# A change to a kernel

A Trainium2 kernel in raw Bass. Each change is traced through the code before it is run; then its result is given, and at the end why.

## The inputs

The reference program's inputs, by name, type and shape:

~~~text
L0_attn_x: float32 [8, 256, 128]
L0_attn_w_qkv: float32 [384, 128]
L0_attn_w_out: float32 [128, 128]
L0_ffn_w_gate_w: float32 [128, 8]
L0_ffn_w_gate_b: float32 [8]
L0_ffn_W1: float32 [8, 128, 32]
L0_ffn_b1: float32 [8, 32]
L0_ffn_W2: float32 [8, 32, 128]
L0_ffn_b2: float32 [8, 128]
L1_attn_w_kv_down: float32 [128, 128]
L1_attn_w_kv_up: float32 [128, 2048]
L1_attn_w_q: float32 [128, 1024]
L1_attn_w_out: float32 [1024, 128]
L1_ffn_w_in: float32 [512, 128]
L1_ffn_w_out: float32 [128, 256]
L1_ffn_w1: float32 [512, 128]
L1_ffn_w2: float32 [8, 128, 256]
L1_ffn_wg: float32 [2, 128]
L1_ffn_we: float32 [8, 128]
L1_ffn_gb: float32 [2]
L1_ffn_eb: float32 [8]
~~~

## The kernel

This version passes the check below. Parts that the changes do not touch are left out, as marked.

~~~python
from contextlib import ExitStack
import concourse.bass as bass
from concourse import mybir
F32 = mybir.dt.float32
F32R = mybir.dt.float32r
BF16 = mybir.dt.bfloat16
ALU = mybir.AluOpType
ACT = mybir.ActivationFunctionType
AX_X = mybir.AxisListType.X
B, S, D = 8, 256, 128
C = S // 128
NT = B * C
LH, LD = 16, 8
E = 8
SUB = 32
K_TOP = S // 2
NH, HD = 16, 64
NP = NH // 2
HID = 256
# ... lines 20 to 30 stand in the diff
        def sem(name):
            return ctx.enter_context(nc.semaphore(name))
        X = sb("X", [128, NT, D])
        wqkv = sb("wqkv", [128, 3 * D])
        wo0 = sb("wo0", [128, D])
        wg0 = sb("wg0", [128, E])
        bg0 = sb("bg0", [128, E])
        w1a = sb("w1a", [128, 2, 128])
# ... lines 39 to 85 stand in the diff
        gm = sb("gm", [128, NT, 1])
        gs = sb("gs", [128, NT, 1])
# ... lines 88 to 96 left out
        x2_hi, x2_lo = sb("x2_hi", [128, B, S], F32R), sb("x2_lo", [128, B, S], F32R)
# ... lines 98 to 115 left out
        acc4 = sums[:, :, 0:512].rearrange("p c (e d) -> p c e d", e=4)
        acc2 = sums[:, :, 512:768].rearrange("p c (e d) -> p c e d", e=2)
# ... lines 118 to 126 stand in the diff
            a_o a_ot a_to a_x a_ls a_v a_vs a3_va a3_rs a3_vec a3_xn a3_xT a3_hi a3_xs a3_lo a3_lg a3_lgs
# ... lines 128 to 131 left out
        def wait_apart(eng, *waits):
            values = []
            for _, value in waits:
                if not isinstance(value, int):
                    own = eng.alloc_register(f"apart{len(apart_regs)}")
                    apart_regs.append(own)
                    eng.reg_mov(own, value)
                    value = own
                values.append(value)
            eng.wait_ge(s["ld_x"], 16)
            for (name, _), value in zip(waits, values):
                eng.wait_ge(s[name], value)
        def chain(eng, name, base=0):
            count = [0]
            def link(ins, start=None, apart=False):
                count[0] += 1
                ins.then_inc(s[name], 1)
                value = (0 if start is None else start) + base + count[0]
                if apart:
                    wait_apart(eng, (name, value))
# ... lines 152 to 171 stand in the diff
            return min(n, most) if isinstance(n, int) else n
        def mm3(pe, dst, w, m, start=True, stop=True, skip=False):
# ... lines 174 to 202 stand in the diff
            with sp.Fori(0, B) as b:
                sp.wait_ge(s["f_y"], b + 1)
                sp.dma_start(out[:, b, :, :], X[:, :, :].rearrange("p (b c) d -> p b c d", c=C)[:, b, :, :]).then_inc(s["out_done"], 16)
            sp.wait_ge(s["out_done"], 16 * B)
        Xb = X[:, :, :].rearrange("p (b c) d -> p b c d", c=C)
        gcb = gc[:, :, :].rearrange("p (b c) e -> p b c e", c=C)
# ... lines 209 to 237 stand in the diff
                pool.wait_ge(s["s3_o"], b + 1)
                root("s3", b + 1)
            pool.wait_ge(s["s3_h"], B)
            pool.memset(v65[:, :, :, :, HD:HD + 1], 1.0).then_inc(s["ones"], 1)
            def causal_zeros(k, p, b):
# ... lines 243 to 249 left out
            def next_latents(k, p, b):
# ... lines 251 to 253 left out
            def root3(k, p, b):
                if p == NP - 1:
# ... lines 256 to 262 stand in the diff
                    pool.wait_ge(s["f_pr"], 2 * n + 2)
                    pool.tensor_tensor(acc4[:, c], prod[:, c, 0:4, :], prod[:, c, 4:8, :], ALU.add).then_inc(s["f_ad"], 1)
                    pool.wait_ge(s["f_ad"], 2 * n + 1)
                    pool.tensor_tensor(acc2[:, c], acc4[:, c, 0:2, :], acc4[:, c, 2:4, :], ALU.add).then_inc(s["f_ad"], 1)
                    pool.wait_ge(s["f_ad"], 2 * n + 2)
# ... lines 268 to 288 stand in the diff
            with act.Fori(0, B) as b:
# ... lines 290 to 294 left out
                act.copy(x2_hi[:, b, :], PS[:, 3, 0:S]).then_inc(s["s3_hi"], 1)
                act.wait_ge(s["s3_lat"], b + 1)
                act.copy(lat_hi[:, b, :], PS[:, 4, 0:S]).then_inc(s["s3_lhi"], 1)
            act.wait_ge(s["ones"], 2)
            def high_parts(k, p, b):
# ... lines 300 to 302 left out
                for h in range(2):
                    for half in range(2):
                        last = act.activation(qq2[64 * half:64 * half + 64, p % 4, h, :], PS[64 * h:64 * h + 64, 0, 0:S], ACT.Copy,
                                              scale=float(HD) ** -0.5)
# ... lines 307 to 309 left out
            def maxima(k, p, b):
# ... lines 311 to 315 left out
            def exps(k, p, b):
# ... lines 317 to 327 left out
            def next_values(k, p, b):
                if not (isinstance(b, int) and b + 1 >= B):
                    keep_values(b + 1, p)
            def turned3(k, p, b):
                if p == NP - 1:
# ... lines 333 to 335 left out
                    act.copy(xT[:], PS[:, 6, 0:S]).then_inc(s["a3_xs"], 1)
                    act.copy(x3_hi[:, b, :], PS[:, 6, 0:S]).then_inc(s["a3_hi"], 1)
            def logits3(k, p, b):
                if p == NP - 1:
                    act.wait_ge(s["a3_lg"], b + 1)
                    lg = PS[:, 6, 0:C * 10].rearrange("p (c e) -> p c e", c=C)
                    act.copy(gateb[:, b, :, :], lg[:, :, 2:10])
# ... lines 343 to 349 stand in the diff
            act.activation(gd[:], ga[:], ACT.Exp).then_inc(s["s5g_e2"], 1)
            def gated(b, par):
# ... lines 352 to 354 left out
                act.activation(th, PS[:, 0:2, :].rearrange("p n (m t) -> p (n m) t", m=2), ACT.Tanh, scale=0.5).then_inc(s["f_th"], 1)
# ... lines 356 to 358 left out
                act.copy(hT_hi[:, par], hg).then_inc(s["f_ghi"], 1)
            gated(0, 0)
            gated(1, 1)
            with act.Fori(1, B // 2) as i:
                gated(2 * i, 0)
# ... lines 364 to 371 stand in the diff
                link(last, start, apart=True)
# ... lines 373 to 379 stand in the diff
                    last = v.tensor_scalar(xn[:, c, :], Xb[:, b, c, :], mv[:, c, 0:1], rstd[:, c:c + 1],
                                           ALU.subtract, ALU.mult)
                return last
# ... lines 383 to 419 stand in the diff
            wideE = [128, NT, E]
# ... lines 421 to 431 left out
            v.tensor_tensor(ga[:], gate[:], over(gm), ALU.subtract).then_inc(s["s2_d"], 1)
# ... lines 433 to 455 left out
            with v.Fori(0, B) as b:
                link, count = chain(v, "s3_vec")
                st = b * V3
# ... lines 459 to 477 left out
            def row_max(k, p, b):
# ... lines 479 to 483 left out
            def normalise(k, p, b):
# ... lines 485 to 492 left out
            def turned_y(k, p, b):
# ... lines 494 to 499 left out
                v.tensor_tensor(y_lo[:], ps, y_hi[:].bitcast(F32), ALU.subtract).then_inc(s["a_ylo"], 1)
            def output(k, p, b):
                if p == NP - 1:
                    v.wait_ge(s["a_o"], k + 1)
                    v.tensor_copy(oT[:], PS[:, 7, 0:S]).then_inc(s["a_ot"], 1)
            def residual(k, p, b):
                if p == NP - 1:
                    v.wait_ge(s["a_to"], b + 1)
                    v.tensor_tensor(Xb[:, b, :, :], Xb[:, b, :, :], PS[:, 7, S:2 * S].rearrange("p (c d) -> p c d", c=C), ALU.add).then_inc(s["a_x"], 1)
            def norm3(k, p, b):
                if p == NP - 1:
                    link, count = chain(v, "a3_vec")
                    wait_apart(v, ("a_x", b + 1))
                    moments(b, link, b * 2, "a3")
            def apply3(k, p, b):
                if p == NP - 1:
                    normalised(b, "a3", b + 1).then_inc(s["a3_xn"], 1)
            def low3(k, p, b):
# ... lines 518 to 524 stand in the diff
            link(v.tensor_tensor(gate[:], gate[:], bg1[:, None, 2:10].broadcast_to(wideE), ALU.add))
            link(v.tensor_reduce(gm[:], gc[:, :, 0:2], AX_X, ALU.max))
            link(v.memset(ga[:], 0.0))
            v.tensor_tensor(ga[:, :, 0:2], gc[:, :, 0:2], gm[:].broadcast_to([128, NT, 2]), ALU.subtract).then_inc(s["s5g_d"], 1)
# ... lines 529 to 575 left out
            def final(b):
# ... lines 577 to 580 left out
                v.tensor_tensor(Xb[:, b, :, :], Xb[:, b, :, :], acc1, ALU.add).then_inc(s["f_y"], 1)
            def ffn(b, par, more=True):
# ... lines 583 to 594 left out
            with v.Fori(0, B // 2 - 1) as i:
                ffn(2 * i + 1, 1)
                ffn(2 * i + 2, 0)
# ... lines 598 to 662 stand in the diff
                    last = pe.matmul(PS[:, 0, S * half:S * half + S], w1a[:, half, :], x1T[:, b, :], start=True, stop=True)
# ... lines 664 to 675 left out
                pe.wait_ge(s["s3_xn"], b + 1)
# ... lines 677 to 683 stand in the diff
                    pe.wait_ge(s["a_exp"], k - 1)
# ... lines 685 to 690 left out
            def turn_y(k, p, b):
                pe.wait_ge(s["a_yn"], k + 1)
                pe.wait_ge(s["a_vs"], upto(k + 5 + NV, B * NV))
# ... lines 694 to 701 left out
            def project(k, p, b):
# ... lines 703 to 707 left out
            def attend(k, p, b):
# ... lines 709 to 712 left out
                for c in range(C):
                    for h in range(2):
                        dst = PS[:, 5, 65 * (2 * c + h):65 * (2 * c + h) + 65]
# ... lines 716 to 719 left out
            def scores(k, p, b):
# ... lines 721 to 723 left out
                for h in range(2):
                    for c in range(C):
# ... lines 726 to 728 left out
                        last = pe.matmul(PS[:, 1 + h, 256 * c:256 * c + 128], identb[:], maskneg[:], start=False, stop=True,
                                         skip_group_check=True)
                last.then_inc(s["a_s"], 1)
            def values(b, g, *read):
                pe.wait_ge(s["a_ls"], b + 1)
                if read:
                    pe.wait_ge(s[read[0]], read[1])
                t, w = slice(128 * (g % 2), 128 * (g % 2) + 128), slice(S * (g // 2), S * (g // 2) + S)
                mm3(pe, PS[:, 6, 0:S], (ls_hi[:, t], ls_lo[:, t]), (wv_hi[:, w], wv_lo[:, w])).then_inc(s["a_v"], 1)
            def next_values(k, p, b, early=True):
                if early == (p > 0) and not (isinstance(b, int) and b + 1 >= B):
                    values(b + 1, p, *(("a_ylo", k - 4) if from_(k, 5) else ("a_vs", NV + k)))
            def first_values(k, p, b):
                next_values(k, p, b, early=False)
            def scores_t(k, p, b):
# ... lines 744 to 746 left out
                for h in range(2):
                    pe.matmul(PS[:, 3 + h, 0:384], sel2r[:, h, :], negc[:, p % 2, :], start=True, stop=False, skip_group_check=True)
                    for c in range(C):
                        t, kt = slice(128 * c, S), slice(128 * c, 128 * c + 128)
                        dst = PS[:, 3 + h, 256 * c:256 + 128 * c]
# ... lines 752 to 754 left out
            def add_output(k, p, b):
# ... lines 756 to 761 left out
            def turn_output(k, p, b):
                if p == NP - 1:
                    pe.wait_ge(s["a_ot"], b + 1)
                    for c in range(C):
                        last = pe.transpose(PS[:, 7, S + 128 * c:S + 128 * c + 128], oT[:, 128 * c:128 * c + 128], ident[:])
                    last.then_inc(s["a_to"], 1)
            def turn3(k, p, b):
                if p == NP - 1:
                    pe.wait_ge(s["a3_xn"], b + 1)
                    pe.wait_ge(s["a_vs"], upto(k + 10 + NV, B * NV))
                    pe.wait_ge(s["a_ylo"], upto(k + 5, NK))
                    transposes(6, xn, "a3_xT")
            def logits3(k, p, b):
                if p == NP - 1:
                    pe.wait_ge(s["a3_xs"], b + 1)
                    pe.wait_ge(s["a_vs"], upto(k + 11 + NV, B * NV))
                    pe.wait_ge(s["a3_lo"], b + 1)
                    pe.wait_ge(s["a_ylo"], upto(k + 6, NK))
                    for c in range(C):
                        last = pe.matmul(PS[:, 6, 10 * c:10 * c + 10], xT[:, 128 * c:128 * c + 128], wg1[:], start=True, stop=True)
# ... lines 782 to 789 stand in the diff
                if from_(b, 1):
# ... lines 791 to 823 left out
            with pe.Fori(0, B // 2 - 1) as i:
                hidden(2 * i + 2, 0)
                outputs(2 * i + 1, 1)
# ... lines 827 to 835 stand in the diff
    import concourse.bacc as _bacc
    from concourse.bass_utils import run_bass_kernel_spmd as _run
    i = {k: np.asarray(a) for k, a in inputs.items()}
    HDIM = NH * HD
    p = np.arange(128)
    j = np.arange(128)
    a = {
        "x": i["L0_attn_x"].reshape(NT, 128, D).transpose(1, 0, 2),
        "wqkv0": i["L0_attn_w_qkv"].T, "wout0": i["L0_attn_w_out"].T,
        "wgate0": i["L0_ffn_w_gate_w"], "bgate0": np.broadcast_to(i["L0_ffn_w_gate_b"], (128, E)),
        "w1_0": i["L0_ffn_W1"].reshape(2, 4, D, SUB).transpose(2, 0, 1, 3).reshape(128, 2, 128),
# ... lines 847 to 867 stand in the diff
    }
# ... lines 869 to 878 left out
~~~

## The check

Each version is built for the chip and then run in the instruction-level simulator with its race detector on. The run must end, and the outputs must be finite and agree with the reference within bounds. A version can fail by a data race, a semaphore race, a deadlock, NaN or inf, wrong values, a read of memory that it has not written, or a refusal by the build. The simulator fills memory that was never written with NaN and refuses most reads of bytes that still belong to an earlier tile. The race detector takes semaphore waits and drains, with what follows from them, as order. Queue order serves between TensorE's matmuls and transposes, except in the row-tile case below; on another engine it does not order a compute instruction's write after an earlier compute instruction's read, whatever the distance. It also counts as data races, when nothing orders them, two engines on one PSUM bank and 32-partition quadrant, reads included; two matmuls from different row tiles of one tiling mode into one bank and quadrant; and two Pool instructions in which different Q7 cores both read or both write the same 16 partitions, the cores being counted from each operand's start partition. A wait on an engine's compute instruction covers its earlier compute instructions. Most reads of SBUF or PSUM bytes last written under another tensor's name are refused, padding included.

## Change 1, to the kernel above

~~~diff
--- before.py
+++ after.py
@@ -20,11 +20,13 @@
 LN_EPS = 1e-5
 EPS = 1e-6
 NV = 4 * C
+KV = LH * (LD + 1) * LD
+CUTS = dict(down=128, kup=NH * HD, vup=NH * HD, q=NH * HD, out=NP * D, hid=1024, exp=2048, ffn=256)
+CHUNK = sum(CUTS.values()) // NT
 NK = B * NP
 LAST_LAG = 10
-def build(nc, x_in, wqkv0, wout0, wgate0, bgate0, w1_0, b1_0, w2_0, b2_0, wdown, wkup, wvup, wq1, wout1,
-          win1, w1_1, wff1, wexp1, wgate1, bgate1, c_ident, c_identb, c_causal, c_maskneg, c_mask4,
-          c_block, c_expand, c_sel2, c_desc, out):
+def build(nc, x_in, wqkv0, wout0, wgate0, bgate0, w1_0, b1_0, w2_0, b2_0, wcut, wgate1, bgate1,
+          c_ident, c_identb, c_causal, c_maskneg, c_expand, c_sel2, c_desc, out):
     with ExitStack() as ctx:
         def sb(name, shape, dt=F32):
             return ctx.enter_context(nc.sbuf_tensor(name, shape, dt))
@@ -39,47 +41,46 @@
         b1a = sb("b1a", [128, 2])
         w2a = sb("w2a", [128, 2, D])
         b2a = sb("b2a", [E, D])
-        wstage = sb("wstage", [128, 2, 1024])
-        wd_hi, wd_lo = sb("wd_hi", [128, 128], F32R), sb("wd_lo", [128, 128], F32R)
-        wk_hi, wk_lo = sb("wk_hi", [128, 1024], F32R), sb("wk_lo", [128, 1024], F32R)
-        wv_hi, wv_lo = sb("wv_hi", [128, 1024], F32R), sb("wv_lo", [128, 1024], F32R)
-        wq_hi, wq_lo = sb("wq_hi", [128, 1024], F32R), sb("wq_lo", [128, 1024], F32R)
-        wo_hi, wo_lo = sb("wo_hi", [128, 1024], F32R), sb("wo_lo", [128, 1024], F32R)
-        wh_hi, wh_lo = sb("wh_hi", [128, 1024], F32R), sb("wh_lo", [128, 1024], F32R)
-        we_hi, we_lo = sb("we_hi", [128, 2048], F32R), sb("we_lo", [128, 2048], F32R)
-        wf_hi, wf_lo = sb("wf_hi", [128, 256], F32R), sb("wf_lo", [128, 256], F32R)
+        wstage = sb("wstage", [128, 2, CHUNK])
+        whi, wlo = (sb(n, [128, NT * CHUNK], F32R) for n in ("whi", "wlo"))
+        at, parts = 0, {}
+        for name, cols in CUTS.items():
+            parts[name] = (whi[:, at:at + cols], wlo[:, at:at + cols])
+            at += cols
+        whic, wloc = (w[:, :].rearrange("p (k c) -> p k c", k=NT) for w in (whi, wlo))
+        (wd_hi, wd_lo), (wk_hi, wk_lo), (wv_hi, wv_lo), (wq_hi, wq_lo) = (parts[n] for n in ("down", "kup", "vup", "q"))
+        (wo_hi, wo_lo), (wh_hi, wh_lo), (we_hi, we_lo), (wf_hi, wf_lo) = (parts[n] for n in ("out", "hid", "exp", "ffn"))
         wg1 = sb("wg1", [128, 10])
         bg1 = sb("bg1", [128, 10])
         ident = sb("ident", [128, 128])
         identb = sb("identb", [128, 128], BF16)
         causal = sb("causal", [128, 128])
         maskneg = sb("maskneg", [128, 128], BF16)
-        mask4 = sb("mask4", [128, 4])
-        block9 = sb("block9", [128, LH, LD + 1])
+        ones = sb("ones", [128, 128])
         expand = sb("expand", [E, 2, 128], BF16)
         sel2 = sb("sel2", [2, 2, 128])
         sel2r = sb("sel2r", [2, 2, 128], F32R)
         desc = sb("desc", [128, E])
-        stats = sb("stats", [128, C, 6])
-        mv = sb("mv", [128, C, 2])
-        veps = sb("veps", [128, C])
-        rstd = sb("rstd", [128, C])
-        neghalf = sb("neghalf", [128, C])
+        stats = sb("stats", [128, NT, 6])
+        mv = sb("mv", [128, NT, 2])
+        veps = sb("veps", [128, NT])
+        rstd = sb("rstd", [128, NT])
+        neghalf = sb("neghalf", [128, NT])
         xn = sb("xn", [128, C, D])
         xT = sb("xT", [128, S])
-        qkm = sb("qkm", [128, 2, S])
-        qk = sb("qk", [128, 2, S])
-        v9 = sb("v9", [128, C, LH, LD + 1])
+        oT = sb("oT", [128, S])
+        early = sb("early", [128, 2 * C * NH * (HD + 1)])
         mid = sb("mid", [128, 2 * 2 * 512])
-        qblk = mid[:, 0:4 * S].rearrange("p (j t) -> p j t", j=4)
-        k0 = sb("k0", [128, 128])
-        state = sb("state", [128, LH, LD + 1])
-        early = sb("early", [128, 2 * C * NH * (HD + 1)])
-        sm = early[:, B * S:B * S + LH * 128].rearrange("p (h t) -> p h t", h=LH)
-        den0 = sb("den0", [128, LH, 1])
-        rden0 = sb("rden0", [128, LH, 1])
+        xna = mid[:, :].rearrange("p (n d) -> p n d", n=NT)
+        kv = early[:, 0:3 * KV].rearrange("p (n a) -> p n a", n=3)
+        qk = early[:, 3 * KV:3 * KV + C * 2 * D].rearrange("p (c a) -> p c a", c=C)
+        nd = early[:, 3 * KV + C * 2 * D:3 * KV + C * 2 * D + KV // LD]
+        v9 = sb("v9", [128, C, LD + 1, LH])
+        neg = sb("neg", [128, 2 * D])
+        ex = sb("ex", [128, C, 2 * D])
+        mul = sb("mul", [128, KV])
+        den0 = sb("den0", [128, LH])
         o0 = sb("o0", [128, C, D])
-        oT = sb("oT", [128, S])
         x1T = early[:, 0:B * S].rearrange("p (b t) -> p b t", b=B)
         gate = sb("gate", [128, NT, E])
         ga, gb_, gc, gd = (sb(f"g{i}", [128, NT, E]) for i in range(4))
@@ -118,9 +119,9 @@
         acc1 = sums[:, :, 768:896]
         PS = ctx.enter_context(nc.psum_tensor("PS", [128, 8, 512], F32))
         block = ctx.enter_context(nc.Block())
-        names = """ld_x ld_c1 ld_w0 ld_w1 ld_st0 ld_st1 st_free ones w_split w_hi out_done
-            s1_va s1_rs s3_va s3_rs nh s1_xn s1_xT s1_xTs s1_qk s1_v s1_min s1_exp s1_phi s1_vs s1_blk s1_kT s1_k0 s1_st s1_stm
-            s1_sc s1_sm s1_pv s1_o s1_oT s1_oTs s1_pr s1_xn1 s1_x1T s1_x1s s1_lg s1_lgs s1_vec
+        names = """ld_x ld_w0 ld_w1 ld_st0 ld_st1 ones w_split w_hi out_done
+            s1_va s1_rs s3_va s3_rs nh s1_xn s1_xT s1_xTs s1_qkv s1_rel s1_exp s1_vs s1_phi s1_kv s1_pre s1_mul
+            s1_red s1_o s1_oT s1_oTs s1_pr s1_res s1_x1T s1_x1s s1_lg s1_lgs s1_vec
             s2_vec s2_d s2_e s2_rt s2_rT s2_rTs s2_sel s2_dma
             s3_selc s3_h s3_g s3_m s3_hm s3_o s3_xn s3_xT s3_hi s3_lo s3_lat s3_lhi s3_llo s3_vec
             a_proj a_hi a_lo a_s a_max a_c a_cs a_st a_exp a_msk a_y a_rec a_yn a_yT a_yhi a_ylo
@@ -152,20 +153,28 @@
                 else:
                     eng.wait_ge(s[name], value)
             return link, count
-        def pipeline(eng, stages):
-            def steps(b, count=NP):
+        def pipeline(eng, stages, per, total, peel, tail, last):
+            def steps(b, count=per):
                 for p in range(count):
                     for lag, stage in stages:
-                        k = NP * b + (p - lag)
-                        if isinstance(k, int) and not 0 <= k < NK:
+                        k = per * b + (p - lag)
+                        if isinstance(k, int) and not 0 <= k < total:
                             continue
-                        stage(k, (p - lag) % NP, b + (p - lag) // NP)
-            steps(0)
-            steps(1)
-            with eng.Fori(2, B - 1) as b:
+                        stage(k, (p - lag) % per, b + (p - lag) // per)
+            blocks = total // per
+            for b in range(peel):
                 steps(b)
-            steps(B - 1)
-            steps(B, LAST_LAG)
+            with eng.Fori(peel, blocks - tail) as b:
+                steps(b)
+            for b in range(blocks - tail, blocks):
+                steps(b)
+            steps(blocks, last)
+        def tiles(eng, stages):
+            pipeline(eng, stages, C, NT, 3, 1, 4)
+        def pairs(eng, stages):
+            pipeline(eng, stages, NP, NK, 2, 1, LAST_LAG)
+        def sequences(eng, stages):
+            pipeline(eng, stages, 2, B, 2, 0, 1)
         def from_(k, n):
             return not isinstance(k, int) or k >= n
         def upto(n, most):
@@ -174,29 +183,25 @@
             pe.matmul(dst, w[0], m[1], start=start, stop=False, skip_group_check=skip)
             pe.matmul(dst, w[1], m[0], start=False, stop=False, skip_group_check=skip)
             return pe.matmul(dst, w[0], m[0], start=False, stop=stop, skip_group_check=skip)
-        def c1024(w):
-            return w
-        cut = [(wdown, wd_hi[:], wd_lo[:], 128), (wkup, wk_hi[:], wk_lo[:], 1024),
-               (wvup, wv_hi[:], wv_lo[:], 1024), (wq1, wq_hi[:], wq_lo[:], 1024),
-               (wout1, wo_hi[:], wo_lo[:], 1024), (win1, wh_hi[:, 0:512], wh_lo[:, 0:512], 512),
-               (w1_1, wh_hi[:, 512:1024], wh_lo[:, 512:1024], 512),
-               (wexp1[:, 0:1024], we_hi[:, 0:1024], we_lo[:, 0:1024], 1024),
-               (wexp1[:, 1024:2048], we_hi[:, 1024:2048], we_lo[:, 1024:2048], 1024),
-               (wff1, wf_hi[:], wf_lo[:], 256)]
         @block.sync
         def _(sp):
-            sp.dma_start(X[:], x_in).then_inc(s["ld_x"], 16)
-            for dst, src in ((ident, c_ident), (wqkv, wqkv0), (mask4, c_mask4), (causal, c_causal),
-                             (block9, c_block), (wo0, wout0), (wg0, wgate0)):
+            for n in range(4):
+                sp.dma_start(X[:, 4 * n:4 * n + 4, :], x_in[:, 4 * n:4 * n + 4, :]).then_inc(s["ld_x"], 16)
+                if n == 0:
+                    for dst, src in ((ident, c_ident), (wqkv, wqkv0)):
+                        sp.dma_start(dst[:], src).then_inc(s["ld_w0"], 16)
+            for dst, src in ((causal, c_causal), (wo0, wout0), (wg0, wgate0)):
                 sp.dma_start(dst[:], src).then_inc(s["ld_w0"], 16)
+            for n in range(2):
+                sp.dma_start(wstage[:, n, :], wcut[:, n, :]).then_inc(s[f"ld_st{n}"], 16)
             for dst, src in ((bg0, bgate0), (w1a, w1_0), (b1a, b1_0), (w2a, w2_0), (b2a, b2_0),
                              (expand, c_expand), (identb, c_identb), (maskneg, c_maskneg),
                              (sel2, c_sel2), (desc, c_desc), (wg1, wgate1), (bg1, bgate1)):
                 sp.dma_start(dst[:], src).then_inc(s["ld_w1"], 16)
-            for n, (src, _, _, cols) in enumerate(cut):
-                if n >= 2:
-                    sp.wait_ge(s["w_split"], n - 1)
-                sp.dma_start(wstage[:, n % 2, 0:cols], src).then_inc(s[f"ld_st{n % 2}"], 16)
+            with sp.Fori(1, B) as b:
+                for c in range(C):
+                    sp.wait_ge(s["w_split"], C * b + (c - 1))
+                    sp.dma_start(wstage[:, c, :], wcut[:, C * b + c, :]).then_inc(s[f"ld_st{c}"], 16)
             sp.wait_ge(s["s2_sel"], 1)
             for b in range(B):
                 sp.dma_start(sele[:, b, :], selb[E * b:E * b + E, :]).then_inc(s["s2_dma"], 16)
@@ -209,29 +214,33 @@
         gateb = gate[:, :, :].rearrange("p (b c) e -> p b c e", c=C)
         @block.gpsimd
         def _(pool):
-            pool.memset(v9[:, :, :, LD:LD + 1], 1.0).then_inc(s["ones"], 1)
+            pool.memset(v9[:, :, LD, :], 1.0)
+            pool.memset(ones[:], 1.0).then_inc(s["ones"], 1)
             pool.memset(neghalf[:], -0.5).then_inc(s["nh"], 1)
             pool.wait_ge(s["nh"], 1)
-            def root(stage, n):
+            def root(stage, n, tiles=C):
                 pool.wait_ge(s[stage + "_va"], n)
-                pool.tensor_tensor(rstd[:], veps[:], neghalf[:], ALU.pow).then_inc(s[stage + "_rs"], 1)
-            def split(n):
-                _, hi, lo, cols = cut[n]
-                pool.wait_ge(s[f"ld_st{n % 2}"], 16 * (n // 2 + 1))
-                pool.tensor_copy(hi, wstage[:, n % 2, 0:cols]).then_inc(s["w_hi"], 1)
-                pool.wait_ge(s["w_hi"], n + 1)
-                pool.tensor_tensor(lo, wstage[:, n % 2, 0:cols], hi.bitcast(F32), ALU.subtract).then_inc(s["w_split"], 1)
-            pool.wait_ge(s["ld_w0"], 16 * 7)
-            with pool.Fori(0, B) as b:
-                root("s1", 2 * b + 1)
-                pool.wait_ge(s["s1_phi"], b + 1)
-                pool.tensor_tensor(qblk, qk[:, 0:1, :].broadcast_to([128, 4, S]),
-                                   mask4[:, :, None].broadcast_to([128, 4, S]), ALU.mult).then_inc(s["s1_blk"], 1)
-                root("s1", 2 * b + 2)
-            for n in range(len(cut)):
-                split(n)
+                pool.tensor_tensor(rstd[:, 0:tiles], veps[:, 0:tiles], neghalf[:, 0:tiles], ALU.pow).then_inc(s[stage + "_rs"], 1)
+            def key_values(k, c, b):
+                if c == 0 and from_(k, 4):
+                    pool.wait_ge(s["s1_pre"], k - 2)
+                if c == 1 and from_(k, 2):
+                    pool.wait_ge(s["s1_pre"], k - 1)
+                pool.wait_ge(s["s1_vs"], k + 1)
+                pool.wait_ge(s["s1_phi"], k + 1)
+                slot = kv[:, b % 2, :] if c == 0 else kv[:, 2, :]
+                pool.tensor_tensor(slot.rearrange("p (e h d) -> p e h d", e=LD + 1, h=LH),
+                                   v9[:, c, :, :][:, :, :, None].broadcast_to([128, LD + 1, LH, LD]),
+                                   qk[:, c, D:2 * D].rearrange("p (h d) -> p h d", h=LH)[:, None, :, :].broadcast_to([128, LD + 1, LH, LD]),
+                                   ALU.mult).then_inc(s["s1_kv"], 1)
+            def cut_low(k, c, b):
+                pool.wait_ge(s["w_hi"], k + 1)
+                pool.tensor_tensor(wloc[:, k, :], wstage[:, c, :], whic[:, k, :].bitcast(F32), ALU.subtract).then_inc(s["w_split"], 1)
+            root("s1", 1, NT)
+            tiles(pool, ((1, key_values), (1, cut_low)))
+            root("s1", 2, NT)
             pool.wait_ge(s["ld_w1"], 16 * 12)
-            pool.tensor_copy(sel2r[:], sel2[:]).then_inc(s["w_hi"], 1)
+            pool.tensor_copy(sel2r[:], sel2[:]).then_inc(s["w_split"], 1)
             pool.wait_ge(s["s2_dma"], 16 * B)
             with pool.Fori(0, B) as b:
                 pool.tensor_copy(selc[:], sele[:, b, :]).then_inc(s["s3_selc"], 1)
@@ -256,7 +265,7 @@
                     root("a3", b + 1)
             pool.wait_ge(s["s3_llo"], B)
             latents(0)
-            pipeline(pool, ((0, next_latents), (3, causal_zeros), (7, root3)))
+            pairs(pool, ((0, next_latents), (3, causal_zeros), (7, root3)))
             with pool.Fori(0, B) as b:
                 for c in range(C):
                     n = C * b + c
@@ -268,21 +277,42 @@
                     pool.tensor_tensor(acc1[:, c], acc2[:, c, 0, :], acc2[:, c, 1, :], ALU.add).then_inc(s["f_s1"], 1)
         @block.scalar
         def _(act):
+            def turned_output(k, c, b):
+                act.wait_ge(s["s1_oT"], k + 1)
+                act.wait_ge(s["s1_xT"], upto(k + 5, NT))
+                if from_(k, 2):
+                    act.wait_ge(s["s1_pr"], k - 1)
+                act.copy(oT[:, 128 * c:128 * c + 128], PS[:, 6, 128:256]).then_inc(s["s1_oTs"], 1)
+            def turned_tokens(k, c, b):
+                act.wait_ge(s["s1_xT"], k + 1)
+                if from_(k, 2):
+                    act.wait_ge(s["s1_qkv"], k - 1)
+                act.copy(xT[:, 128 * c:128 * c + 128], PS[:, 6, 0:128]).then_inc(s["s1_xTs"], 1)
+            def exponentials(k, c, b):
+                act.wait_ge(s["s1_qkv"], k + 1)
+                act.activation(neg[:], PS[:, 7, 0:2 * D], ACT.Relu, scale=-1.0).then_inc(s["s1_rel"], 1)
+                if from_(k, 2):
+                    act.wait_ge(s["s1_kv"], k - 1)
+                act.copy(v9[:, c, 0:LD, :], PS[:, 7, 2 * D:3 * D].rearrange("p (h e) -> p e h", h=LH)).then_inc(s["s1_vs"], 1)
+                if from_(k, 2):
+                    act.wait_ge(s["s1_phi"], k - 1)
+                act.wait_ge(s["s1_rel"], k + 1)
+                act.activation(ex[:, c, :], neg[:], ACT.Exp, scale=-1.0).then_inc(s["s1_exp"], 1)
+            def cut_high(k, c, b):
+                act.wait_ge(s[f"ld_st{c}"], 16 * (b + 1))
+                act.copy(whic[:, k, :], wstage[:, c, :]).then_inc(s["w_hi"], 1)
             act.wait_ge(s["ones"], 1)
-            with act.Fori(0, B) as b:
-                act.wait_ge(s["s1_xT"], b + 1)
-                act.copy(xT[:], PS[:, 0, 0:S]).then_inc(s["s1_xTs"], 1)
-                act.wait_ge(s["s1_v"], b + 1)
-                act.copy(v9[:, :, :, 0:LD], PS[:, 2, 0:S].rearrange("p (c h d) -> p c h d", c=C, h=LH)).then_inc(s["s1_vs"], 1)
-                act.wait_ge(s["s1_min"], b + 1)
-                act.activation(qkm[:], qkm[:], ACT.Exp).then_inc(s["s1_exp"], 1)
-                act.wait_ge(s["s1_kT"], b + 1)
-                act.copy(k0[:], PS[:, 2, 0:128]).then_inc(s["s1_k0"], 1)
-                act.wait_ge(s["s1_oT"], b + 1)
-                act.copy(oT[:], PS[:, 0, 0:S]).then_inc(s["s1_oTs"], 1)
+            tiles(act, ((4, turned_output), (0, turned_tokens), (1, exponentials), (1, cut_high)))
+            def turned1(b, par, _):
                 act.wait_ge(s["s1_x1T"], b + 1)
-                act.copy(xT[:], PS[:, 0, 0:S]).then_inc(s["s1_x1s"], 1)
-                act.copy(x1T[:, b, :], PS[:, 0, 0:S]).then_inc(s["s1_x1s"], 1)
+                if from_(b, 2):
+                    act.wait_ge(s["s1_lg"], b - 1)
+                act.copy((xT, oT)[par][:], PS[:, par, 0:S]).then_inc(s["s1_x1s"], 1)
+                act.copy(x1T[:, b, :], PS[:, par, 0:S]).then_inc(s["s1_x1s"], 1)
+            def logits1(b, par, _):
+                act.wait_ge(s["s1_lg"], b + 1)
+                act.copy(gateb[:, b, :, :], PS[:, 2 + par, 0:C * E].rearrange("p (c e) -> p c e", c=C)).then_inc(s["s1_lgs"], 1)
+            sequences(act, ((0, turned1), (1, logits1)))
             act.wait_ge(s["s2_d"], 1)
             act.activation(gb_[:], ga[:], ACT.Exp).then_inc(s["s2_e"], 1)
             act.wait_ge(s["ld_w1"], 16 * 12)
@@ -343,7 +373,7 @@
                     act.copy(gcb[:, b, :, 0:2], lg[:, :, 0:2]).then_inc(s["a3_lgs"], 1)
             for g in range(NV):
                 keep_values(0, g)
-            pipeline(act, ((0, high_parts), (2, maxima), (0, next_values), (9, turned3), (10, logits3), (3, exps)))
+            pairs(act, ((0, high_parts), (2, maxima), (0, next_values), (9, turned3), (10, logits3), (3, exps)))
             act.wait_ge(s["s5g_d"], 1)
             act.activation(gb_[:], ga[:], ACT.Exp).then_inc(s["s5g_e"], 1)
             act.wait_ge(s["s5g_d"], 2)
@@ -364,8 +394,22 @@
                 gated(2 * i + 1, 1)
         @block.vector
         def _(v):
-            v.wait_ge(s["ld_x"], 16)
-            v.wait_ge(s["ld_w0"], 16 * 7)
+            def normalise_all(n, x_ready):
+                for k in range(NT):
+                    if x_ready:
+                        x_ready(k)
+                    last = v.bn_stats(stats[:, k, :], X[:, k, :])
+                last.then_inc(s["s1_vec"], 1)
+                v.wait_ge(s["s1_vec"], 2 * n - 1)
+                for k in range(NT):
+                    last = v.bn_aggr(mv[:, k, :], stats[:, k, :])
+                last.then_inc(s["s1_vec"], 1)
+                v.wait_ge(s["s1_vec"], 2 * n)
+                v.tensor_scalar(veps[:], mv[:, :, 1], LN_EPS, None, ALU.add).then_inc(s["s1_va"], 1)
+                v.wait_ge(s["s1_rs"], n)
+                for k in range(NT):
+                    v.tensor_scalar(xna[:, k, :], X[:, k, :], mv[:, k, 0:1], rstd[:, k:k + 1],
+                                    ALU.subtract, ALU.mult).then_inc(s["s1_xn"], 1)
             def moments(b, link, start, stage):
                 for c in range(C):
                     last = v.bn_stats(stats[:, c, :], Xb[:, b, c, :])
@@ -373,7 +417,7 @@
                 for c in range(C):
                     last = v.bn_aggr(mv[:, c, :], stats[:, c, :])
                 link(last, start)
-                v.tensor_scalar(veps[:], mv[:, :, 1], LN_EPS, None, ALU.add).then_inc(s[stage + "_va"], 1)
+                v.tensor_scalar(veps[:, 0:C], mv[:, 0:C, 1], LN_EPS, None, ALU.add).then_inc(s[stage + "_va"], 1)
             def normalised(b, stage, n):
                 v.wait_ge(s[stage + "_rs"], n)
                 for c in range(C):
@@ -383,37 +427,40 @@
             def layernorm(b, link, start, stage, n):
                 moments(b, link, start, stage)
                 return normalised(b, stage, n)
-            V1 = 9
-            with v.Fori(0, B) as b:
-                link, count = chain(v, "s1_vec")
-                st = b * V1
-                layernorm(b, link, st, "s1", 2 * b + 1).then_inc(s["s1_xn"], 1)
-                v.wait_ge(s["s1_qk"], b + 1)
-                v.tensor_scalar(qkm[:], PS[:, 1, :].rearrange("p (n t) -> p n t", n=2), 0.0, None, ALU.min).then_inc(s["s1_min"], 1)
-                v.wait_ge(s["s1_exp"], b + 1)
-                v.scalar_tensor_tensor(out=qk[:], in0=PS[:, 1, :].rearrange("p (n t) -> p n t", n=2), scalar=0.0,
-                                       in1=qkm[:], op0=ALU.max, op1=ALU.add).then_inc(s["s1_phi"], 1)
-                v.wait_ge(s["s1_st"], b + 1)
-                v.tensor_tensor(state[:], PS[:, 2, 128:272].rearrange("p (h d) -> p h d", h=LH), block9[:], ALU.mult).then_inc(s["s1_stm"], 1)
-                for c in range(C):
-                    v.wait_ge(s["s1_sc"], b * C + c + 1)
-                    if c:
-                        v.wait_ge(s["s1_pv"], b * C + c)
-                    v.tensor_tensor(sm, PS[:, 3:7, :].rearrange("p g (j t) -> p (g j) t", j=4),
-                                    causal[:, None, :].broadcast_to([128, LH, 128]), ALU.mult).then_inc(s["s1_sm"], 1)
-                    v.wait_ge(s["s1_pv"], b * C + c + 1)
-                    pv = PS[:, 7, 0:144].rearrange("p (h d) -> p h d", h=LH)
-                    link(v.tensor_scalar(den0[:], pv[:, :, LD:LD + 1], EPS, None, ALU.max), st)
-                    link(v.reciprocal(rden0[:], den0[:]), st)
-                    v.tensor_tensor(o0[:, c, :].rearrange("p (h d) -> p h d", h=LH), pv[:, :, 0:LD],
-                                    rden0[:].broadcast_to([128, LH, LD]), ALU.mult).then_inc(s["s1_o"], 1)
-                v.wait_ge(s["s1_pr"], b + 1)
-                link(v.tensor_tensor(Xb[:, b, :, :], Xb[:, b, :, :], PS[:, 1, 0:S].rearrange("p (c d) -> p c d", c=C), ALU.add), st, apart=True)
-                layernorm(b, link, st, "s1", 2 * b + 2).then_inc(s["s1_xn1"], 1)
-                wait_apart(v, ("s1_lg", b + 1))
-                v.tensor_copy(gateb[:, b, :, :], PS[:, 7, 256:256 + C * E].rearrange("p (c e) -> p c e", c=C)).then_inc(s["s1_lgs"], 1)
-                N1 = count[0]
-            assert N1 == V1, N1
+            def part_ready(k):
+                if k % 4 == 0:
+                    v.wait_ge(s["ld_x"], 16 * (k // 4 + 1))
+            normalise_all(1, part_ready)
+            def features(k, c, b):
+                if from_(k, 2):
+                    v.wait_ge(s["s1_kv"], k - 1)
+                v.wait_ge(s["s1_exp"], k + 1)
+                v.scalar_tensor_tensor(out=qk[:, c, :], in0=PS[:, 7, 0:2 * D], scalar=0.0,
+                                       in1=ex[:, c, :], op0=ALU.max, op1=ALU.add).then_inc(s["s1_phi"], 1)
+            def times_queries(k, c, b):
+                v.wait_ge(s["s1_pre"], k + 1)
+                v.tensor_tensor(mul[:].rearrange("p (g e a) -> p g e a", g=3, e=3),
+                                PS[:, 3 * c:3 * c + 3, 0:3 * D].rearrange("p g (e a) -> p g e a", e=3),
+                                qk[:, c, 0:D][:, None, None, :].broadcast_to([128, 3, 3, D]), ALU.mult).then_inc(s["s1_mul"], 1)
+            def attention(k, c, b):
+                v.wait_ge(s["s1_mul"], k + 1)
+                v.tensor_reduce(nd, mul[:].rearrange("p (n d) -> p n d", d=LD), AX_X, ALU.add).then_inc(s["s1_red"], 1)
+                v.wait_ge(s["s1_red"], 3 * k + 1)
+                v.tensor_scalar(den0[:], nd[:, LH * LD:LH * LD + LH], EPS, None, ALU.max).then_inc(s["s1_red"], 1)
+                v.wait_ge(s["s1_red"], 3 * k + 2)
+                v.reciprocal(den0[:], den0[:]).then_inc(s["s1_red"], 1)
+                v.wait_ge(s["s1_red"], 3 * k + 3)
+                if from_(k, 2):
+                    v.wait_ge(s["s1_oT"], k - 1)
+                v.tensor_tensor(o0[:, c, :].rearrange("p (h e) -> p e h", h=LH),
+                                nd[:, 0:LH * LD].rearrange("p (e h) -> p e h", e=LD),
+                                den0[:][:, None, :].broadcast_to([128, LD, LH]), ALU.mult).then_inc(s["s1_o"], 1)
+            def residual1(k, c, b):
+                v.wait_ge(s["s1_pr"], k + 1)
+                v.tensor_tensor(X[:, k, :], X[:, k, :], PS[:, 3 * c + 2, 3 * D:4 * D], ALU.add).then_inc(s["s1_res"], 1)
+            tiles(v, ((3, times_queries), (4, residual1), (1, features), (3, attention)))
+            v.wait_ge(s["s1_res"], NT)
+            normalise_all(2, None)
             link, _ = chain(v, "s2_vec")
             v.wait_ge(s["s1_lgs"], B)
             v.wait_ge(s["ld_w1"], 16 * 12)
@@ -518,7 +565,7 @@
                 if p == NP - 1:
                     v.wait_ge(s["a3_hi"], b + 1)
                     v.tensor_tensor(x3_lo[:, b, :], PS[:, 6, 0:S], x3_hi[:, b, :].bitcast(F32), ALU.subtract).then_inc(s["a3_lo"], 1)
-            pipeline(v, ((5, turned_y), (6, output), (0, low_parts), (1, row_max), (9, low3), (4, normalise), (6, residual), (7, norm3), (8, apply3)))
+            pairs(v, ((5, turned_y), (6, output), (0, low_parts), (1, row_max), (9, low3), (4, normalise), (6, residual), (7, norm3), (8, apply3)))
             v.wait_ge(s["a3_lgs"], B)
             link, _ = chain(v, "s5g_vec")
             link(v.tensor_tensor(gc[:, :, 0:2], gc[:, :, 0:2], bg1[:, None, 0:2].broadcast_to([128, NT, 2]), ALU.add))
@@ -598,65 +645,69 @@
             ffn(B - 1, 1, more=False)
         @block.tensor
         def _(pe):
-            pe.wait_ge(s["ld_w0"], 16 * 7)
             def transposes(bank, src, sem_name):
                 for c in range(C):
                     last = pe.transpose(PS[:, bank, 128 * c:128 * c + 128], src[:, c, :], ident[:])
                 last.then_inc(s[sem_name], 1)
-            with pe.Fori(0, B) as b:
-                pe.wait_ge(s["s1_xn"], b + 1)
-                transposes(0, xn, "s1_xT")
-                pe.wait_ge(s["s1_xTs"], b + 1)
-                for n in range(2):
-                    last = pe.matmul(PS[:, 1, S * n:S * n + S], wqkv[:, D * n:D * n + D], xT[:], start=True, stop=True)
-                last.then_inc(s["s1_qk"], 1)
-                for c in range(C):
-                    last = pe.matmul(PS[:, 2, 128 * c:128 * c + 128], xT[:, 128 * c:128 * c + 128], wqkv[:, 2 * D:3 * D],
-                                     start=True, stop=True)
-                last.then_inc(s["s1_v"], 1)
-                pe.wait_ge(s["s1_phi"], b + 1)
-                pe.wait_ge(s["s1_vs"], b + 1)
-                pe.transpose(PS[:, 2, 0:128], qk[:, 1, 0:128], ident[:]).then_inc(s["s1_kT"], 1)
-                pe.wait_ge(s["s1_k0"], b + 1)
-                pe.matmul(PS[:, 2, 128:272], k0[:], v9[:, 0, :, :].rearrange("p h d -> p (h d)"), start=True, stop=True).then_inc(s["s1_st"], 1)
-                pe.wait_ge(s["s1_blk"], b + 1)
-                for c in range(C):
-                    if c:
-                        pe.wait_ge(s["s1_sm"], b * C + c)
-                    for g in range(4):
-                        last = pe.matmul(PS[:, 3 + g, :].rearrange("p (j t) -> p j t", j=4),
-                                         qk[32 * g:32 * g + 32, 1, 128 * c:128 * c + 128],
-                                         qblk[32 * g:32 * g + 32, :, 128 * c:128 * c + 128], start=True, stop=True)
-                    last.then_inc(s["s1_sc"], 1)
-                    pe.wait_ge(s["s1_sm"], b * C + c + 1)
-                    if c:
-                        pe.wait_ge(s["s1_o"], b * C + c)
-                        pe.wait_ge(s["s1_stm"], b + 1)
-                        pe.matmul(PS[:, 7, 0:144], qk[:, 0, 128:256], state[:].rearrange("p h d -> p (h d)"),
-                                  start=True, stop=False, skip_group_check=True)
-                    for h in range(LH):
-                        last = pe.matmul(PS[:, 7, 9 * h:9 * h + 9], sm[:, h, :], v9[:, c, h, :], start=(c == 0), stop=True,
-                                         skip_group_check=True)
-                    last.then_inc(s["s1_pv"], 1)
-                pe.wait_ge(s["s1_o"], C * b + C)
-                transposes(0, o0, "s1_oT")
-                pe.wait_ge(s["s1_oTs"], b + 1)
-                for c in range(C):
-                    last = pe.matmul(PS[:, 1, 128 * c:128 * c + 128], oT[:, 128 * c:128 * c + 128], wo0[:], start=True, stop=True)
-                last.then_inc(s["s1_pr"], 1)
-                pe.wait_ge(s["s1_xn1"], b + 1)
-                transposes(0, xn, "s1_x1T")
-                pe.wait_ge(s["s1_x1s"], 2 * b + 2)
-                for c in range(C):
-                    last = pe.matmul(PS[:, 7, 256 + E * c:256 + E * c + E], xT[:, 128 * c:128 * c + 128], wg0[:], start=True, stop=True)
+            def turn_output(k, c, b):
+                pe.wait_ge(s["s1_o"], k + 1)
+                pe.wait_ge(s["s1_xTs"], upto(k + 4, NT))
+                if from_(k, 1):
+                    pe.wait_ge(s["s1_oTs"], k)
+                pe.transpose(PS[:, 6, 128:256], o0[:, c, :], ident[:]).then_inc(s["s1_oT"], 1)
+            def turn_tokens(k, c, b):
+                pe.wait_ge(s["s1_xn"], k + 1)
+                if from_(k, 1):
+                    pe.wait_ge(s["s1_xTs"], k)
+                if from_(k, 5):
+                    pe.wait_ge(s["s1_oTs"], k - 4)
+                pe.transpose(PS[:, 6, 0:128], xna[:, k, :], ident[:]).then_inc(s["s1_xT"], 1)
+            def project1(k, c, b):
+                pe.wait_ge(s["s1_xTs"], k + 1)
+                if from_(k, 1):
+                    pe.wait_ge(s["s1_phi"], k)
+                pe.matmul(PS[:, 7, 0:3 * D], xT[:, 128 * c:128 * c + 128], wqkv[:], start=True, stop=True).then_inc(s["s1_qkv"], 1)
+            def project_output(k, c, b):
+                pe.wait_ge(s["s1_oTs"], k + 1)
+                pe.matmul(PS[:, 3 * c + 2, 3 * D:4 * D], oT[:, 128 * c:128 * c + 128], wo0[:], start=True, stop=True).then_inc(s["s1_pr"], 1)
+            def states(k, c, b):
+                pe.wait_ge(s["s1_kv"], k + 1)
+                if from_(k, 2):
+                    pe.wait_ge(s["s1_mul"], k - 1)
+                for g in range(3):
+                    if g == 2 and from_(k, 2):
+                        pe.wait_ge(s["s1_res"], k - 1)
+                    w, dst = slice(3 * D * g, 3 * D * g + 3 * D), PS[:, 3 * c + g, 0:3 * D]
+                    if c == 0:
+                        last = pe.matmul(dst, causal[:], kv[:, b % 2, w], start=True, stop=True)
+                    else:
+                        pe.matmul(dst, causal[:], kv[:, 2, w], start=True, stop=False)
+                        last = pe.matmul(dst, ones[:], kv[:, b % 2, w], start=False, stop=True)
+                last.then_inc(s["s1_pre"], 1)
+            pe.wait_ge(s["ld_w0"], 16 * 5)
+            pe.wait_ge(s["ones"], 1)
+            tiles(pe, ((4, turn_output), (0, turn_tokens), (1, project1), (4, project_output), (2, states)))
+            def turn1(b, par, _):
+                pe.wait_ge(s["s1_xn"], NT + C * b + C)
+                if from_(b, 2):
+                    pe.wait_ge(s["s1_x1s"], 2 * b - 2)
+                for c in range(C):
+                    last = pe.transpose(PS[:, par, 128 * c:128 * c + 128], xna[:, C * b + c, :], ident[:])
+                last.then_inc(s["s1_x1T"], 1)
+            def logits1(b, par, _):
+                pe.wait_ge(s["s1_x1s"], 2 * b + 1)
+                if from_(b, 2):
+                    pe.wait_ge(s["s1_lgs"], b - 1)
+                for c in range(C):
+                    last = pe.matmul(PS[:, 2 + par, E * c:E * c + E], (xT, oT)[par][:, 128 * c:128 * c + 128], wg0[:], start=True, stop=True)
                 last.then_inc(s["s1_lg"], 1)
+            sequences(pe, ((0, turn1), (1, logits1)))
             pe.wait_ge(s["s2_rt"], 1)
             for c in range(C):
                 last = pe.transpose(PS[0:B * E, 0, 128 * c:128 * c + 128], route[:, c, :, :].rearrange("p b e -> p (b e)"), ident[:])
             last.then_inc(s["s2_rT"], 1)
             pe.wait_ge(s["ld_w1"], 16 * 12)
-            pe.wait_ge(s["w_split"], len(cut))
-            pe.wait_ge(s["w_hi"], len(cut) + 1)
+            pe.wait_ge(s["w_split"], NT + 1)
             pe.wait_ge(s["s2_dma"], 16 * B)
             with pe.Fori(0, B) as b:
                 for half in range(2):
@@ -677,7 +728,7 @@
                 transposes(3, xn, "s3_xT")
                 pe.wait_ge(s["s3_hi"], b + 1)
                 pe.wait_ge(s["s3_lo"], b + 1)
-                mm3(pe, PS[:, 4, 0:S], (wd_hi[:], wd_lo[:]), (x2_hi[:, b, :], x2_lo[:, b, :])).then_inc(s["s3_lat"], 1)
+                mm3(pe, PS[:, 4, 0:S], (wd_hi, wd_lo), (x2_hi[:, b, :], x2_lo[:, b, :])).then_inc(s["s3_lat"], 1)
                 pe.wait_ge(s["s3_llo"], b + 1)
             def turn_max(k, p, b):
                 if from_(k, 2):
@@ -782,8 +833,8 @@
                     last.then_inc(s["a3_lg"], 1)
             for g in range(NV):
                 values(0, g, *(("a_vs", g) if g else ()))
-            pipeline(pe, ((0, project), (5, turn_y), (1, scores), (2, turn_max), (0, next_values), (4, attend), (0, first_values), (9, turn3),
-                          (10, logits3), (6, turn_output), (3, scores_t), (5, add_output)))
+            pairs(pe, ((0, project), (5, turn_y), (1, scores), (2, turn_max), (0, next_values), (4, attend), (0, first_values), (9, turn3),
+                       (10, logits3), (6, turn_output), (3, scores_t), (5, add_output)))
             pe.wait_ge(s["a3_lo"], B)
             pe.wait_ge(s["a3_lgs"], B)
             def hidden(b, par):
@@ -827,9 +878,8 @@
                 hidden(2 * i + 3, 1)
                 outputs(2 * i + 2, 0)
             outputs(B - 1, 1)
-_INS = ["x", "wqkv0", "wout0", "wgate0", "bgate0", "w1_0", "b1_0", "w2_0", "b2_0", "wdown", "wkup", "wvup",
-        "wq1", "wout1", "win1", "w1_1", "wff1", "wexp1", "wgate1", "bgate1", "c_ident", "c_identb", "c_causal",
-        "c_maskneg", "c_mask4", "c_block", "c_expand", "c_sel2", "c_desc"]
+_INS = ["x", "wqkv0", "wout0", "wgate0", "bgate0", "w1_0", "b1_0", "w2_0", "b2_0", "wcut", "wgate1", "bgate1",
+        "c_ident", "c_identb", "c_causal", "c_maskneg", "c_expand", "c_sel2", "c_desc"]
 def kernel(**inputs):
     import ml_dtypes
     import numpy as np
@@ -847,21 +897,18 @@
         "b1_0": i["L0_ffn_b1"].reshape(2, 128).T,
         "w2_0": i["L0_ffn_W2"].reshape(2, 128, D).transpose(1, 0, 2),
         "b2_0": i["L0_ffn_b2"],
-        "wdown": i["L1_attn_w_kv_down"],
-        "wkup": i["L1_attn_w_kv_up"][:, :HDIM], "wvup": i["L1_attn_w_kv_up"][:, HDIM:],
-        "wq1": i["L1_attn_w_q"],
-        "wout1": i["L1_attn_w_out"].reshape(NP, 128, D).transpose(1, 0, 2).reshape(128, NP * D),
-        "win1": i["L1_ffn_w_in"].T, "w1_1": i["L1_ffn_w1"].T,
-        "wff1": i["L1_ffn_w_out"].T.reshape(2, 128, D).transpose(1, 0, 2).reshape(128, 2 * D),
-        "wexp1": i["L1_ffn_w2"].transpose(2, 0, 1).reshape(2, 128, E, D).transpose(1, 0, 2, 3).reshape(128, 2 * E * D),
+        "wcut": np.concatenate([
+            i["L1_attn_w_kv_down"], i["L1_attn_w_kv_up"][:, :HDIM], i["L1_attn_w_kv_up"][:, HDIM:], i["L1_attn_w_q"],
+            i["L1_attn_w_out"].reshape(NP, 128, D).transpose(1, 0, 2).reshape(128, NP * D),
+            i["L1_ffn_w_in"].T, i["L1_ffn_w1"].T,
+            i["L1_ffn_w2"].transpose(2, 0, 1).reshape(2, 128, E, D).transpose(1, 0, 2, 3).reshape(128, 2 * E * D),
+            i["L1_ffn_w_out"].T.reshape(2, 128, D).transpose(1, 0, 2).reshape(128, 2 * D)], axis=1).reshape(128, NT, CHUNK),
         "wgate1": np.concatenate([i["L1_ffn_wg"], i["L1_ffn_we"]]).T,
         "bgate1": np.broadcast_to(np.concatenate([i["L1_ffn_gb"], i["L1_ffn_eb"]]), (128, 10)),
         "c_ident": np.eye(128, dtype=np.float32),
         "c_identb": np.eye(128, dtype=ml_dtypes.bfloat16),
         "c_causal": (j[None, :] >= p[:, None]).astype(np.float32),
         "c_maskneg": np.where(j[None, :] > p[:, None], -1e30, 0.0).astype(ml_dtypes.bfloat16),
-        "c_mask4": ((p[:, None] // LD) % 4 == np.arange(4)).astype(np.float32),
-        "c_block": np.broadcast_to(((p[:, None] // LD) == np.arange(LH))[:, :, None], (128, LH, LD + 1)).astype(np.float32),
         "c_expand": (np.arange(E)[:, None, None] == 4 * np.arange(2)[None, :, None] + j // SUB).astype(ml_dtypes.bfloat16),
         "c_sel2": np.broadcast_to(np.eye(2, dtype=np.float32)[:, :, None], (2, 2, 128)),
         "c_desc": np.broadcast_to(np.arange(E, 0, -1, dtype=np.float32), (128, E)),
~~~

### Trace

1. The diff, hunk by hunk.
 - Constants: `KV`=16·9·8=1152, `CUTS` sums to 7552, `CHUNK`=472.
 - SBUF: packed `whi`/`wlo`, new `wstage`, `ones`, 16-tile `stats/mv/veps/rstd`; `xna` over `mid`; `kv`, `qk`, `nd` over `early`; new `neg`, `ex`, `mul`.
 - Semaphores: many s1 names renamed.
 - `pipeline` is generalised into `tiles`, `pairs`, `sequences`.
 - SP: `X` arrives in four DMAs on `ld_x`; weights arrive in chunks on `ld_st0/1`.
 - Pool: `key_values`, `cut_low`, root over 16 tiles.
 - ACT: the s1 stages and `cut_high`.
 - DVE: `normalise_all`, `features`, `times_queries`, `attention`, `residual1`.
 - PE: states in banks 0-5, transposes in bank 6, qkv in bank 7.
 - Host: `wcut`; mask4 and block are dropped.

2. Sizes. `kv` takes 3·1152=3456 columns, `qk` ends at 3968 and `nd` at 4112; `early` has 2·2·16·65=4160. `mid` has 2048=16·128. The host concatenation has 128+3·1024+1024+512+512+2048+256=7552 columns in the order of `CUTS`. These views fit.

3. Pipeline trips. For `tiles`: blocks=8, peel 0-2, loop 3-6, then 7, then four more steps. Step j runs 0..19, so lag 4 reaches k=15. In the loop the smallest k at lag 4 is 2, so every `from_(k,2)` is true of a real k; `from_(k,5)` sees k≥6. `upto(k+5,NT)` in the loop reaches 14, under 16. For `sequences`: b 0..7, with the last lag-1 trip at 7. `pairs` repeats the old trips. `b % 2` inside the loop indexes `kv` by a loop expression; what the builder makes of that is not printed.

4. The load of `X`. SP issues four DMAs with no wait among them: `sp.dma_start(X[:, 4 * n:4 * n + 4, :], ...).then_inc(s["ld_x"], 16)`. DVE takes them one at a time: `v.wait_ge(s["ld_x"], 16 * (k // 4 + 1))`, so values 16, 32, 48 and 64. Which DMA meets 16? All four, plus two on `ld_w0`, can be in flight. The Trainium skill's DMA page states that completion is not FIFO per issuing engine, and that with two DMAs in flight on one semaphore a wait for an intermediate multiple of 16 can pass on the later one's increments. Value 16 can therefore be met by increments of DMA 1, 2 or 3 before DMA 0 has landed. Then `bn_stats(stats[:, 0, :], X[:, 0, :])` reads bytes that are still arriving. No later line closes this; only 64 names a unique state. This is a finding: the waits for 16, 32 and 48 can be met by different increments.

5. Do the other loads share the fault? PE waits `ld_w0` for 16·5, which is all of them, and `ld_w1` is awaited at 16·12. `ld_st{c}` has one DMA in flight: chunk k is issued after `w_split` ≥ k-1, `cut_low(k-2)` being done after `ld_st` was awaited by `cut_high`. Both are sound.

6. Bank 6. PE step j: `turn_output(j-4)` waits `s1_xTs` j and `s1_oTs` j-4; `turn_tokens(j)` then writes columns 0:128. ACT's read of columns 128:256 waits `s1_xT` ≥ k+5=j+1, after that write. The next `turn_output` waits `s1_xTs` j+1 and `s1_oTs` j-3. PE and ACT stay apart.

7. Bank 7. `project1(k)` waits `s1_phi` k, behind `features(k-1)`, which waited `s1_exp` k, and that follows the relu and the v9 copy. ACT and DVE reads do not meet. The same chain orders relu(k)'s write of `neg` after exp(k-1)'s read.

8. Banks 0-5. `states(k)` waits `s1_mul` k-1 for its bank half, and for g=2 `s1_res` k-1. `project_output(j-4)` writes bank 3c+2 while `times_queries` may be reading there. `times_queries(j-4)` is done, since `s1_o` j-3 was awaited. `times_queries(j-2)`, same half, needs `states(j-2)`, queued after it. Conversely `residual1(k)` reads bank 3c+2 and `states(k+2)` g=2 waits for it. These close.

9. `kv` slots. For c=0 the pool waits `s1_pre` k-2, so `states(k-3)`, last reader of that `b%2` slot, is done. For c=1 it waits k-1, so `states(k-2)` is done.

10. `qk` slot c. `features(k)` writes `qk[:, c, :]`. Its earlier readers are `key_values(k-2)`, covered by `s1_kv` ≥ k-1, and `times_queries(k-2)` on DVE itself. The DVE order is `((3, times_queries), (4, residual1), (1, features), (3, attention))`. At j=3 `times_queries(0)` reads `qk[:,0,0:128]`, then `features(2)` writes it, waiting only `s1_kv` 1 and `s1_exp` 3. Does `s1_exp` 3 imply `s1_mul` 1? ACT waits `s1_qkv` 3; PE's `project1(2)` waits `s1_phi` 2 and `s1_xTs` 3; the `states(0)` before it waits for no `s1_mul`. It does not. At j=9, `residual1(5)` needs `s1_pr` 6, reaching attention(5), while `times_queries(6)` is the reader. `attention`'s `s1_mul` wait stands after `features`. Queue order on DVE is not order for a write after a read in this check, so this is a data race, met at the third step.

11. Other DVE reuse. `mul` is rewritten after attention's `s1_red` waits. `nd` and `den0` are rewritten by attention(k) after `residual1(k-1)`, whose `s1_pr` k leads back through `s1_oTs` and `s1_oT` to `s1_o` k. `mv`, `stats` and `xna` in the second pass follow `s1_res` NT, which follows PE's waits on `s1_xn` 16. Ordered.

12. Second pass. `turn1` waits `s1_xn` 16+2b+2. `turned1` writes `xT`/`oT` by parity after `s1_lg` b-1; `x1T` overlays `kv`, whose last PE read precedes. No circular wait appears in the steps run.

13. Weighing. Two faults stand. The shared `ld_x` waits are ambiguous at the first DVE instruction. The unordered rewrite of `qk` comes only after the first normalisation, on every schedule. The earlier one is a wait that different increments can meet, so a semaphore race is expected first; a data race on `qk` or `X` is the next likeliest report.

Verdict before the run: it fails with a semaphore race (chance of passing: 8 in 100).

### Result

The version was refused by the build.

~~~text
AssertionError: a register-held lhsT / LDWEIGHTS address is not supported with float32 operands
  line 173, in tiles: pipeline(eng, stages, C, NT, 3, 1, 4)
  line 168, in pipeline: steps(b)
  line 163, in steps: stage(k, (p - lag) % per, b + (p - lag) // per)
  line 664, in turn_tokens: pe.transpose(PS[:, 6, 0:128], xna[:, k, :], ident[:]).then_inc(s["s1_xT"], 1)
~~~

## Trying a fix

The message refuses a float32 stationary operand whose address sits in a register. `turn_tokens` gives `xna[:, k, :]` as the transposed, hence stationary, operand; in the peeled blocks `k` is an int, but under `eng.Fori(3, 7)` it is a loop expression. Change 1's tile pipeline set this off. `turn1` repeats the slip with `xna[:, C * b + c, :]`. A repair must make both addresses static: unrolling only PE's two s1 pipelines does so, keeps every count, and needs no extra staging copy. The try also closes both faults the trace found. Step 4: three increments sources besides the first can meet `ld_x` 16, so each part of `X` gets its own semaphore. Step 10: `features(k)` must wait for `s1_mul` k-1 before rewriting `qk`.

~~~diff
--- before.py
+++ after.py
@@ -120,5 +120,5 @@
         PS = ctx.enter_context(nc.psum_tensor("PS", [128, 8, 512], F32))
         block = ctx.enter_context(nc.Block())
-        names = """ld_x ld_w0 ld_w1 ld_st0 ld_st1 ones w_split w_hi out_done
+        names = """ld_x ld_x1 ld_x2 ld_x3 ld_w0 ld_w1 ld_st0 ld_st1 ones w_split w_hi out_done
             s1_va s1_rs s3_va s3_rs nh s1_xn s1_xT s1_xTs s1_qkv s1_rel s1_exp s1_vs s1_phi s1_kv s1_pre s1_mul
             s1_red s1_o s1_oT s1_oTs s1_pr s1_res s1_x1T s1_x1s s1_lg s1_lgs s1_vec
@@ -165,6 +165,7 @@
             for b in range(peel):
                 steps(b)
-            with eng.Fori(peel, blocks - tail) as b:
-                steps(b)
+            if peel < blocks - tail:
+                with eng.Fori(peel, blocks - tail) as b:
+                    steps(b)
             for b in range(blocks - tail, blocks):
                 steps(b)
@@ -187,5 +188,5 @@
         def _(sp):
             for n in range(4):
-                sp.dma_start(X[:, 4 * n:4 * n + 4, :], x_in[:, 4 * n:4 * n + 4, :]).then_inc(s["ld_x"], 16)
+                sp.dma_start(X[:, 4 * n:4 * n + 4, :], x_in[:, 4 * n:4 * n + 4, :]).then_inc(s[f"ld_x{n or ''}"], 16)
                 if n == 0:
                     for dst, src in ((ident, c_ident), (wqkv, wqkv0)):
@@ -430,9 +431,10 @@
             def part_ready(k):
                 if k % 4 == 0:
-                    v.wait_ge(s["ld_x"], 16 * (k // 4 + 1))
+                    v.wait_ge(s[f"ld_x{k // 4 or ''}"], 16)
             normalise_all(1, part_ready)
             def features(k, c, b):
                 if from_(k, 2):
                     v.wait_ge(s["s1_kv"], k - 1)
+                    v.wait_ge(s["s1_mul"], k - 1)
                 v.wait_ge(s["s1_exp"], k + 1)
                 v.scalar_tensor_tensor(out=qk[:, c, :], in0=PS[:, 7, 0:2 * D], scalar=0.0,
@@ -687,5 +689,5 @@
             pe.wait_ge(s["ld_w0"], 16 * 5)
             pe.wait_ge(s["ones"], 1)
-            tiles(pe, ((4, turn_output), (0, turn_tokens), (1, project1), (4, project_output), (2, states)))
+            pipeline(pe, ((4, turn_output), (0, turn_tokens), (1, project1), (4, project_output), (2, states)), C, NT, B - 1, 1, 4)
             def turn1(b, par, _):
                 pe.wait_ge(s["s1_xn"], NT + C * b + C)
@@ -702,5 +704,5 @@
                     last = pe.matmul(PS[:, 2 + par, E * c:E * c + E], (xT, oT)[par][:, 128 * c:128 * c + 128], wg0[:], start=True, stop=True)
                 last.then_inc(s["s1_lg"], 1)
-            sequences(pe, ((0, turn1), (1, logits1)))
+            pipeline(pe, ((0, turn1), (1, logits1)), 2, B, B // 2, 0, 1)
             pe.wait_ge(s["s2_rt"], 1)
             for c in range(C):
~~~

PE now sees only integer tile numbers, so both float32 transposes have fixed addresses. Each `ld_x` semaphore counts one DMA, and the value 16 in `wait_apart` stays exact. `times_queries(k-2)` precedes `features(k)` in the DVE queue, so the new wait cannot deadlock. The risks are three more semaphores and PE code after the refused line, never reached so far, where left-out lines index the packed weight views. A pass is more likely than not. Chance of passing: 68 in 100.

The patched version passed the check.

The build now accepts PE's stage and the check passes; the patched version was not run on a chip. The patch cures the fault. It gives up PE's two short s1 loops for longer unrolled code; a source indexed by c, as `xn` is, would also have had a fixed address. The `ld_x` and `s1_mul` hunks were not tested alone. "PE now sees only integer tile numbers" holds for those two pipelines; `pairs(pe, ...)` keeps its loop.

## Why change 1 failed

The deciding rule comes from the build's message: a float32 stationary operand needs an address fixed when the kernel is built. In a transpose the data is that operand. Before the change PE transposed `xn` through `src[:, c, :]`, where c is a Python number even inside `Fori`, so the address never moved with the loop.

Two more rules bear on the patch, though no run reported either. Increments of DMAs in flight on one semaphore are not ordered among themselves, so only the full total is safe to await. On VectorE queue order alone does not order a write after an earlier read in this check, and neither a wait that covers the read nor a drain stood between the read in `times_queries` and the write in `features`.

On a chip. The build refuses this version, so no program exists and nothing reaches a chip.

The trace in hindsight. No step examined `xna[:, k, :]` as an operand. Step 3 noted a loop index in `kv[:, b % 2, :]` but did not carry it to the transposes; step 12 wrote `turn1`'s counts and passed over its source. Comparing stationary operands would have drawn attention: the printed TensorE code before the change keeps them at fixed addresses (`xn` by c, `w1a[:, half, :]`), with loop indices on moving operands such as `x1T[:, b, :]`.

Step 4's ambiguous `ld_x` waits match a stated DMA rule, and step 10's unordered rewrite of `qk` stands on the printed lines. The patched version closes both; neither fault was met in a run, since the build stopped first. Step 10's "third step" is j=3, the fourth. Step 13 ranked run-time faults without checking whether the build would accept each operand.

To carry over. When a change moves TensorE work into a `Fori` or enlarges a tile so that the loop value indexes it, check each float32 transpose source and matmul `lhsT` for an address that depends on the loop value, before ranking any race.
